# A change to a kernel

A Trainium2 kernel in raw Bass. Each change is traced through the code before it is run; then its result is given, and at the end why.

## The inputs

The reference program's inputs, by name, type and shape:

~~~text
x: float32 [32, 128, 128]
ctx_1024: float32 [32, 128, 128]
mask_BxS2_if1: int32 [32, 128]
mask_BxS2_ik1: int32 [32, 128]
L0_xattn_W0: float32 [128, 128]
L0_xattn_W1: float32 [128, 128]
L0_ffn_router_w: float32 [8, 128]
L0_ffn_w1: float32 [8, 512, 128]
L0_ffn_b1: float32 [8, 512]
L0_ffn_w2: float32 [8, 128, 512]
L0_ffn_b2: float32 [8, 128]
L1_xattn_Wq: float32 [128, 128]
L1_xattn_bq: float32 [128]
L1_xattn_Wk: float32 [128, 128]
L1_xattn_bk: float32 [128]
L1_xattn_Wv: float32 [128, 128]
L1_xattn_bv: float32 [128]
L1_xattn_Wp: float32 [128, 128]
L1_xattn_bp: float32 [128]
L1_ffn_router_w: float32 [8, 128]
L1_ffn_router_b: float32 [8]
L1_ffn_W: float32 [8, 128, 256]
L1_ffn_V: float32 [8, 128, 256]
L1_ffn_W_out: float32 [8, 256, 128]
L2_xattn_ln1_w: float32 [128]
L2_xattn_ln1_b: float32 [128]
L2_xattn_ln2_w: float32 [128]
L2_xattn_ln2_b: float32 [128]
L2_xattn_Wq: float32 [128, 1024]
L2_xattn_Wkv: float32 [128, 2048]
L2_xattn_Wo: float32 [1024, 128]
L2_ffn_gate_w: float32 [128, 8]
L2_ffn_gate_up_w: float32 [8, 128, 512]
L2_ffn_down_w: float32 [8, 256, 128]
L3_xattn_Wq_w: float32 [128, 128]
L3_xattn_Wq_b: float32 [128]
L3_xattn_Wk_w: float32 [128, 128]
L3_xattn_Wk_b: float32 [128]
L3_ffn_gate_w: float32 [128, 8]
L3_ffn_w1: float32 [8, 128, 512]
L3_ffn_b1: float32 [8, 512]
L3_ffn_w2: float32 [8, 512, 128]
L3_ffn_b2: float32 [8, 128]
~~~

## The kernel

This version passes the check below. Parts that the changes do not touch are left out, as marked.

~~~python
from contextlib import ExitStack
import itertools
import concourse.bass as bass
from concourse import mybir
import numpy as np
ALU = mybir.AluOpType
ACT = mybir.ActivationFunctionType
AX = mybir.AxisListType
F32 = mybir.dt.float32
BF16 = mybir.dt.bfloat16
I32 = mybir.dt.int32
U32 = mybir.dt.uint32
F32R = mybir.dt.float32r
F16 = mybir.dt.float16
P = 128
B = 32
G = 4
NG = B // G
E = 8
# ... lines 20 to 46 left out
    def __init__(self, counter, names, behind=0):
        self.base, self.names = counter.value + behind, names
        self.counter, self.seen = counter, 0
# ... lines 50 to 53 left out
    def at(self, turn, name):
        return turn * len(self.names) + (self.base + self.names.index(name) + 1)
    def close(self, turns):
        assert self.names == [] or (self.seen and self.seen % len(self.names) == 0), (self.seen, len(self.names))
        self.counter.value = self.base + turns * len(self.names)
# ... lines 59 to 61 left out
    def link(self, ins=None):
        self.eng.drain()
class Counter:
    def __init__(self, sem):
        self.sem, self.value = sem, 0
# ... lines 67 to 73 left out
        self.PE, self.ACT, self.DVE, self.POOL = (Steps(c, n, k) for c, n, k in zip(counters, (pe, act, dve, pool), behind))
# ... lines 75 to 77 left out
def build(nc, A, out):
    with ExitStack() as top:
# ... lines 80 to 87 left out
        def counter(name):
            return Counter(top.enter_context(nc.semaphore(name)))
        ps = top.enter_context(nc.psum_tensor("psum_banks", [P, 8, 512], F32))
        bank = [ps[:, i, :] for i in range(8)]
        X = sb("x_rows", [P, B, P])
# ... lines 93 to 106 left out
        ident = sb("ident", [P, P])
# ... lines 108 to 112 left out
        router = sb("router", [P, 4, E])
# ... lines 114 to 116 left out
        MX = sb("top_logits", [P, B, E])
        IX = sb("top_experts", [P, B, E])
        LG = sb("logits", [P, B, E])
# ... lines 120 to 160 left out
        act_done = counter("act_done")
        dve_done = counter("dve_done")
        pool_done = counter("pool_done")
# ... lines 164 to 195 left out
        latents_normed = counter("latents_normed")
        context_normed = counter("context_normed")
        latents_turned = counter("latents_turned")
        context_turned = counter("context_turned")
# ... lines 200 to 205 stand in the diff
        sums_turned = counter("sums_turned")
        sums_added = counter("sums_added")
        tail_stored = counter("tail_stored")
        tail_turned_made = counter("tail_turned_made")
        tail_kept = counter("tail_kept")
        logits_made = counter("logits_made")
        logits_read = counter("logits_read")
        y_turned = counter("y_turned")
        y_hi = counter("y_hi")
        y_kept = counter("y_kept")
        y_added = counter("y_added")
        pads_made = counter("pads_made")
        pads_stored = counter("pads_stored")
        hot_made = counter("hot_made")
        places_made = counter("places_made")
        places_read = counter("places_read")
# ... lines 222 to 241 left out
        def flat(ap):
            return ap.rearrange("p a d -> p (a d)")
# ... lines 244 to 253 left out
        with ExitStack() as ph:
            block = ph.enter_context(nc.Block())
            @block.sync
            def _(sp):
# ... lines 258 to 262 left out
                sp.dma_start(router[:, 0, :], A["L0_ffn_router_w"].rearrange("e h -> h e"), allow_slow_non_contiguous=True).then_inc(first_weights.sem, 16)
            @block.gpsimd
            def _(pool):
                for c in stream_counters:
                    pool.drain().then_inc(c[3].sem, 1)
                pool.memset(ident[:, :], 0.0).then_inc(pool_done.sem, 1)
                pool.wait_ge(pool_done.sem, 1)
# ... lines 270 to 277 left out
                pool.iota(row_number[:, :], [[P, B]], base=0, channel_multiplier=1, allow_small_or_imprecise_dtypes=True).then_inc(pool_done.sem, 1)
                pool.wait_ge(pool_done.sem, 2)
                pool.affine_select(out=tri[:, :], in_=tri[:, :], compare_op=ALU.is_gt, fill=0.0, base=0,
                                   pattern=[[1, P]], channel_multiplier=-1)
                for base, sign in ((0, 1), (7, -1)):
                    pool.affine_select(out=blocks[:, 0:P].rearrange("p (h c) -> p h c", c=8), in_=blocks[:, 0:P].rearrange("p (h c) -> p h c", c=8),
                                       compare_op=ALU.is_ge, fill=0.0, base=base, pattern=[[-8 * sign, 16], [0, 8]], channel_multiplier=sign)
                    pool.affine_select(out=blocks[:, P:P + 16], in_=blocks[:, P:P + 16], compare_op=ALU.is_ge, fill=0.0, base=base,
                                       pattern=[[-8 * sign, 16]], channel_multiplier=sign).then_inc(pool_done.sem, 1)
                    pool.wait_ge(pool_done.sem, 3 if sign == 1 else 4)
# ... lines 288 to 307 left out
        dve_done.value, pool_done.value = 1, 4
# ... lines 309 to 359 left out
        rows_loaded.value, weights_b.value = 16, 32
# ... lines 361 to 397 left out
        def norm_rows(dve, ch, i, tail, st, src, dst, signal, free=None):
# ... lines 399 to 435 left out
        def combine(dve, ch, g, layer):
            slots = CHOICES[layer]
            for k in range(slots):
                for j in range(G):
                    t = g * G + j
                    xt = flat(X[:, bass.ds(t, 1), :])
# ... lines 442 to 446 left out
        def tile_in(t):
            return lambda j: t[:, j, :]
# ... lines 449 to 455 left out
        def tail_norms(dve, ch, i, SS, st, T, taken=False):
# ... lines 457 to 464 left out
        def tail_dve(dve, ch, g, i, S, tl, logits_bank, hot=None):
            dve.wait_ge(S.pe.sem, S.PE.at(i, "logits"))
            lg, mx = (group(LG, g), group(MX, g)) if isinstance(g, int) else (tl["lg"], tl["mx"])
# ... lines 468 to 491 left out
            pe.wait_ge(S.act.sem, S.ACT.at(i, "tail_turned"))
# ... lines 493 to 522 left out
        def turn_group(pe, bank_, src):
            for j in range(G):
                ins = pe.transpose(bank_[:, j * P:(j + 1) * P], src(j), ident[:, :])
            return ins
        N = W * G
# ... lines 528 to 575 left out
        def count_group(pe, out_, chosen):
            def columns(hot, first, last):
                return hot[:, first:last, :].rearrange("p t e -> p (t e)")
            for k, hot in enumerate(chosen):
                pe.matmul(out_[:, 0:G * E], tri[:, :], columns(hot, 0, G), start=(k == 0), stop=True, skip_group_check=True)
                for d in range(1, G):
                    pe.matmul(out_[:, d * E:G * E], ones[:, :], columns(hot, 0, G - d), start=False, stop=True, skip_group_check=True)
                for j in range(G):
                    ins = pe.matmul(out_[:, G * E:(G + 1) * E], ones[:, :], columns(hot, j, j + 1), start=False, stop=True, skip_group_check=True)
            return ins
        def spread_first(pool, SS, i, w):
            pool.wait_ge(SS[w].act.sem, SS[w].ACT.at(i, "tail_kept"))
# ... lines 588 to 598 left out
        def attention_0():
            with ExitStack() as ph:
                SS = streams(pe=["turn_ctx", "keys"] + [f"{n}{h}" for h in range(2) for n in ("turn_u", "scores", "turn_p", "mixed")],
                             act=["ctx_turned", "keys_kept"] + [f"{n}{h}" for h in range(2) for n in ("u_turned", "exp", "p_turned")],
                             dve=["u_normed", "max0", "u_new", "max1"], pool=["x_and_u"])
                T = []
# ... lines 605 to 613 left out
                FIRST = streams(pe=["kv_in", "kv"], act=["ctx_kept", "k_exp"], dve=["k_less", "v_scaled", "kv_masked"], tail=False, behind=SS)
# ... lines 615 to 941 left out
        HEADS, HD = 16, 64
# ... lines 943 to 956 left out
        QUARTERS = 4
# ... lines 958 to 1164 left out
        def experts(layer):
# ... lines 1166 to 1178 left out
            with ExitStack() as ph:
# ... lines 1180 to 1309 left out
                def _(act):
# ... lines 1311 to 1329 left out
                    if fixed:
                        for whole, parts in HEAD_PARTS:
                            for n in range(QUARTERS):
                                own = slice(n * HEADS // QUARTERS, (n + 1) * HEADS // QUARTERS)
# ... lines 1334 to 1336 left out
                def _(dve):
# ... lines 1338 to 1344 left out
                    def step(k, u):
# ... lines 1346 to 1364 left out
                        if fixed and exists(k):
                            if k < QUARTERS * len(HEAD_PARTS):
                                whole, parts = HEAD_PARTS[k // QUARTERS]
                                n = k % QUARTERS
                                own = slice(n * HEADS // QUARTERS, (n + 1) * HEADS // QUARTERS)
# ... lines 1370 to 1472 left out
        def attention_1(layer_before):
            assert layer_before in SCATTERED
            with ExitStack() as ph:
                SS = streams(pe=["turn_u", "q", "turn_q", "out", "turn_o", "proj"],
                             act=["u_turned", "q_exp", "q_turned", "o_turned"],
                             dve=["u_normed", "q_less", "o"])
                T = []
# ... lines 1480 to 1570 left out
                def _(pe):
# ... lines 1572 to 1582 left out
                    def body(w, i, S, t):
# ... lines 1584 to 1602 left out
                        biased(A_, 3, tile_in(t["uT"]), wsmall[:, 5, :]).then_inc(S.pe.sem, S.PE.tick("proj"))
# ... lines 1604 to 1615 left out
        def attention_2(layer_before):
            assert layer_before in SCATTERED
            with ExitStack() as ph:
                ycopy = sb_in(ph, "y_turned_copy", [P, 4, P])
                yrows = sb_in(ph, "y_rows", [P, 4, 4 * P], F32R)
# ... lines 1621 to 1625 left out
                out_sums = carve(flat(Y1[:, :, :]), 20 * P + 2 * G * (P + 1), [P, 2 * P])
# ... lines 1627 to 1630 left out
                latents = sb_in(ph, "latents_normed", [P, G, P])
                context = sb_in(ph, "context_normed", [P, G, P])
                tails = [carve(flat(Y1[:, :, :]), 20 * P + k * G * (P + 1), [P, G, P + 1]) for k in range(2)]
                last_tails = [carve(flat(XN[:, :, :]), k * G * (P + 1), [P, G, P + 1]) for k in range(2)]
                tail_turned = sb_in(ph, "tail_turned2", [P, G, P])
# ... lines 1636 to 1639 left out
                lg, mx, ix = sb_in(ph, "lg2", [P, G, E]), sb_in(ph, "mx2", [P, G, E]), sb_in(ph, "ix2", [P, G, E], U32)
                lg_f = flat(LG[:, :, :])
                hot = lg_f[:, 0:2 * G * E].rearrange("p (k j e) -> p k j e", k=2, e=E)
                both = lg_f[:, 64:80].bitcast(BF16)
                ends = lg_f[:, 176:184]
                place = lg_f[:, 184:216].rearrange("p (j e) -> p j e", e=E)
# ... lines 1646 to 1650 left out
                UNITS = 4 * B
                PAIRS = B // 2
                CYCLE = 16
                FIRST, LAST = -3, UNITS + 1
                STEPS = LAST - FIRST + 1
                S_BANKS, T_BANK, Z_BANK, Q_BANK, Y_BANK = (0, 2), 4, 5, 6, 7
                PEs = Steps(pe_done, ["probs_turned_0", "scores", "queries", "probs_turned_1", "mixed", "out"])
                ACs = Steps(act_done, ["probs_hi_0", "mixed_hi", "queries_hi", "probs_hi_1", "exp"])
                D = Steps(dve_done, ["probs_lo_0", "inverse", "mixed_kept", "max", "queries_lo", "probs_lo_1"])
# ... lines 1660 to 1663 left out
                def _(sp):
# ... lines 1665 to 1678 left out
                    sp.wait_ge(rows_spread.sem, 16 * 2 * G * NG)
                    load_first_tiles(sp, 2)
                def at(S, m, name):
                    return S.at(m - FIRST, name)
                def there(n):
                    return not isinstance(n, int) or 0 <= n < UNITS
                def norm_there(i):
                    return not isinstance(i, int) or 0 <= i < NG - 1
                def tail_there(i):
                    return not isinstance(i, int) or 1 <= i < NG
                def spread_there(i):
# ... lines 1690 to 1695 stand in the diff
                    return last_spots if isinstance(n, int) and n == NG - 1 else spots
                def signal(eng, S, sem, name, ins):
                    (ins or eng.drain()).then_inc(sem.sem, S.tick(name))
                def all_steps(step):
                    def run(eng):
                        for m in range(FIRST, 2 * CYCLE):
                            step(eng, m // CYCLE, m % CYCLE)
                        with eng.Fori(2, NG - 1) as i:
# ... lines 1704 to 1714 left out
                def _(pool):
                    def copy(p, s, half):
                        def own(parts):
                            return parts.rearrange("p (r h q) -> p r h q", r=2, h=2)[:, :, half, :]
                        y = KVT[:, bass.ds(p * 2, 2), half * P:(half + 1) * P]
                        hi, lo = yparts[:, 2 * s, :], yparts[:, 2 * s + 1, :]
                        pool.tensor_copy(own(hi), y)
                        pool.tensor_copy(own(flat(ycopy[:, :, :])), y)
                        pool.drain()
                        pool.tensor_tensor(own(lo), y, own(hi.bitcast(F32)), ALU.subtract).then_inc(pool_done.sem, 1)
                    def norm_context(n):
# ... lines 1726 to 1731 left out
                        ins.then_inc(context_normed.sem, 1)
# ... lines 1733 to 1739 left out
                    def scale_rows(n, half, dst):
                        at_, own = bass.ds(n * G, G), slice(half * G, (half + 1) * G)
                        pool.tensor_copy(group_scale[:, 3 + half, :], scale_of[:, half, at_])
                        pool.drain()
                        pool.tensor_tensor(dst[:, :, :], X[:, at_, :], row_mv[:, own, 0:1].to_broadcast([P, G, P]), ALU.subtract)
                        pool.drain()
                        return pool.tensor_tensor(dst[:, :, :], dst[:, :, :], group_scale[:, 3 + half, :].unsqueeze(2).to_broadcast([P, G, P]), ALU.mult)
                    def norm_part(n, c):
                        if c in (1, 2):
                            if c == 1:
# ... lines 1750 to 1755 stand in the diff
                            else:
                                pool.drain()
                        if c == 5:
                            if not (isinstance(n, int) and n == 0):
                                pool.wait_ge(context_turned.sem, n)
                            norm_context(n)
                        if c == 9:
                            pool.wait_ge(scales_made.sem, n + 1)
                            if not (isinstance(n, int) and n == 0):
                                pool.wait_ge(latents_turned.sem, n)
                            scale_rows(n, 0, latents).then_inc(latents_normed.sem, 1)
                    def tail_part(n, c):
                        if c == 10:
                            pool.wait_ge(scales_made.sem, n + 3)
                            if not (isinstance(n, int) and n == 0):
                                pool.wait_ge(rows_spread.sem, n * (16 * 2 * G))
                            scale_rows(n, 1, tails[0][:, :, 0:P]).then_inc(tail_ready.sem, 1)
# ... lines 1773 to 1778 stand in the diff
                    SPREAD = {3: (0, 1), 4: (2,), 6: (3, 4), 7: (5, 6), 8: (7,)}
                    def step(eng, i, c):
                        p, s, u, m = place_of(i, c)
                        ins = None
                        if there(m + 1):
                            k = (u + 1) % 2
                            pool.wait_ge(dve_done.sem, at(D, m, "inverse"))
                            ins = pool.tensor_tensor(probs[:, k, :, :], probs[:, k, :, :], rinv[:, k, :].unsqueeze(2).to_broadcast([P, 4, 256]), ALU.mult)
                        signal(pool, SCALED, probs_scaled, "scaled", ins)
                        if norm_there(i):
                            norm_part(i + 1, c)
                        if tail_there(i):
                            tail_part(i - 1, c)
                        if spread_there(i) and not (isinstance(i, int) and i == NG) and c in SPREAD:
# ... lines 1793 to 1799 stand in the diff
                    norm_context(0)
                    pool.wait_ge(turned_kept.sem, 2)
                    copy(0, 0, 0)
                    copy(0, 0, 1)
                    all_steps(step)(pool)
                    spread(NG - 2, range(2 * G))
                    spread(NG - 1, range(2 * G))
                def pe_step(pe, i, c):
# ... lines 1808 to 1812 left out
                    def turn_probs(c):
                        if not there(m):
                            return None
                        for h in range(4):
                            ins = pe.transpose(bank[T_BANK][:, h * P:(h + 1) * P], probs[:, par, h, c * P:(c + 1) * P], ident[:, :])
                        return ins
                    if isinstance(m, int) and m == FIRST:
                        pe.wait_ge(dve_done.sem, D.base)
                    else:
                        pe.wait_ge(dve_done.sem, at(D, m - 1, "probs_lo_1"))
# ... lines 1823 to 1828 stand in the diff
                            for h in range(2):
                                for k, (q, y) in enumerate(PARTS):
# ... lines 1831 to 1848 stand in the diff
                            pe.wait_ge(pool_done.sem, p3 * 2 + (pool_done.value + 2))
                        for h in range(2):
                            for k, (w, y) in enumerate(PARTS):
                                latents_of = yparts[:, 2 * s3 + y, :].rearrange("p (r h q) -> p r h q", r=2, h=2)[:, :, 1, :]
                                ins = pe.matmul(bank[Q_BANK][:, h * 256:(h + 1) * 256].rearrange("p (r q) -> p r q", r=2), wqk_parts[w][:, 2 * u3 + h, :], latents_of,
                                                start=(k == 0), stop=(k == 2))
                    signal(pe, PEs, pe_done, "queries", ins)
                    if there(m):
                        pe.wait_ge(dve_done.sem, at(D, m, "probs_lo_0"))
                    signal(pe, PEs, pe_done, "probs_turned_1", turn_probs(1))
                    ins = None
                    if there(m - 1):
                        pe.wait_ge(dve_done.sem, at(D, m, "mixed_kept"))
                        for r in range(2):
                            for k in range(2):
                                for n, (y, x) in enumerate(PARTS):
                                    ins = pe.matmul(bank[Z_BANK][:, r * 256:(r + 1) * 256], yrows[:, 2 * s1 + y, (2 * r + k) * P:(2 * r + k + 1) * P],
# ... lines 1866 to 1868 left out
                    if there(m - 2):
                        pe.wait_ge(dve_done.sem, at(D, m, "mixed_kept"))
                        if u0 == 0 and not (isinstance(p0, int) and p0 == 0):
                            pe.wait_ge(y_added.sem, p0 + y_added.value)
                        for h in range(2):
                            for k, (w, x) in enumerate(PARTS):
                                rows_of_head = mixed[x][:, par, :].rearrange("p (r h q) -> p r h q", r=2, h=2)[:, :, h, :]
# ... lines 1876 to 1911 stand in the diff
                    act.activation(KVT[:, bass.ds(n * G, G), dst:dst + P], bank[bank_][:, :].rearrange("p (j d) -> p j d", d=P), ACT.Identity,
                                   scale=cols[:, at_:at_ + 1], bias=cols[:, at_ + 1:at_ + 2]).then_inc(turned_kept.sem, 1)
                def roots(act, own, which):
                    act.wait_ge(spread_known.sem, spread_known.value + which)
# ... lines 1916 to 1926 stand in the diff
                    def keep(n, made, bank_, dst, name):
                        ins = None
                        if there(n):
                            act.wait_ge(pe_done.sem, at(PEs, m, made))
# ... lines 1931 to 1950 stand in the diff
                    if there(m + 2):
                        act.wait_ge(dve_done.sem, at(D, m, "max"))
                        for h in range(4):
# ... lines 1954 to 1966 stand in the diff
                    ch.link(ins)
                def aggregate(dve, ch, halves):
# ... lines 1969 to 1980 left out
                def keep_scales(dve, ch, *groups):
                    for half, n in enumerate(groups):
                        if n is not None:
# ... lines 1984 to 1994 stand in the diff
                    if c == 13:
                        for j in range(G):
                            ins = dve.max_index(ix[:, j, :], mx[:, j, :], lg[:, j, :])
                        ch.link(ins)
                    if c == 14:
                        dve.tensor_copy(flat(group(MX, n)), flat(mx[:, :, :]))
                        for k in range(2):
                            dve.tensor_scalar(rows_of(n)[k].bitcast(U32)[:, :, P], row_number[:, bass.ds(n * G, G)], 2.0, float(k), ALU.mult, ALU.add)
# ... lines 2003 to 2012 stand in the diff
                    dve.tensor_copy(to[:, :, :], spot_f[:, :, :]).then_inc(positions_made.sem, 1)
                def mix(dve, ch):
# ... lines 2015 to 2019 left out
                def side_work(dve, ch, i, c):
                    if c == 3 and norm_there(i):
# ... lines 2022 to 2039 left out
                def dve_step(dve, ch, i, c):
                    p, s, u, m = place_of(i, c)
                    par = u % 2
                    def keep_rest(n, hi_made, bank_, hi, lo, name):
                        ins = None
                        if there(n):
                            dve.wait_ge(act_done.sem, at(ACs, m, hi_made))
# ... lines 2047 to 2052 left out
                    if there(m + 1):
                        k = (u + 1) % 2
                        dve.wait_ge(act_done.sem, at(ACs, m - 1, "exp"))
                        ins = dve.reciprocal(rinv[:, k, :], sums[:, k, :])
                    signal(dve, D, dve_done, "inverse", ins)
                    keep_rest(m - 2, "mixed_hi", Z_BANK, mixed[0][:, par, :], mixed[1][:, par, :], "mixed_kept")
                    ins = None
                    if there(m + 2):
# ... lines 2061 to 2073 stand in the diff
                    pe.wait_ge(context_normed.sem, 1)
                    turn_group(pe, bank[Q_BANK], tile_in(context)).then_inc(context_turned.sem, 1)
                    pe.wait_ge(latents_normed.sem, 1)
# ... lines 2077 to 2091 stand in the diff
                    keep_turned(act, 0, Q_BANK, context_turned, 0, 2)
                    roots(act, slice(0, 2 * G), 1)
# ... lines 2094 to 2100 stand in the diff
                @block.vector
                def _(dve):
                    ch = Chain(dve)
                    dve.tensor_scalar(region, iota8[:, :], float(REGION), None, ALU.mult)
                    ch.link(dve.memset(row_mv[:, :, :], 1.0))
                    ch.link(dve.tensor_copy(ends, region))
                    dve.wait_ge(pairs_staged.sem, 16)
                    for k in range(2):
                        for j in range(G):
                            xt = x_tile(0)(j)
                            ins = dve.scalar_tensor_tensor(xt, staged[:, j, k, :], WT[:, k, j:j + 1], xt, ALU.mult, ALU.add)
                        ch.link()
                    dve.sem_inc(pairs_combined.sem, 1)
# ... lines 2114 to 2118 left out
                    for j in range(G):
                        ins = dve.tensor_scalar(latents[:, j, :], x_tile(0)(j), row_mv[:, j, 0:1], row_rstd[:, j:j + 1], ALU.subtract, ALU.mult)
                    ins.then_inc(latents_normed.sem, 1)
# ... lines 2122 to 2128 stand in the diff
                    dve.tensor_scalar(row_work[:, 0, G:2 * G], row_mv[:, G:2 * G, 1], EPS, -0.5, ALU.add, ALU.mult).then_inc(spread_known.sem, 1)
                    dve.wait_ge(roots_made.sem, roots_made.value + 2)
                    refine(dve, ch, 1)
                    for k in range(2):
                        for j in range(G):
# ... lines 2134 to 2141 stand in the diff
                    tile_tables(dve, ch, TILES_TOP2, ends, region, marks, scratch)
                    ch.link()
                    dve.tensor_tensor(scratch[:, 0, 0:B], MX[:, :, 1], MX[:, :, 0], ALU.subtract).then_inc(leads_made.sem, 1)
                    mix(dve, ch)
                for c in (spread_known, roots_made):
                    c.value += 2
                tables_made.value += 1
# ... lines 2149 to 2156 stand in the diff
            with ExitStack() as ph:
                SS = streams(pe=["k", "turn_u", "q", "scores", "turn_p", "mixed"],
                             act=["k_kept", "u_turned", "q_kept", "exp", "p_turned"], dve=["u_normed", "max"])
                T = []
# ... lines 2161 to 2170 left out
                place = sb_in(ph, "place3", [P, N, E])
                ends, region = sb_in(ph, "ends3", [P, E]), sb_in(ph, "region3", [P, E])
# ... lines 2173 to 2189 left out
                def _(pool):
                    for i in range(TURNS):
                        for w in range(W):
                            pool.wait_ge(SS[w].act.sem, SS[w].ACT.at(i, "tail_kept"))
                            pool.wait_ge(positions_made.sem, NG + i * W + w + 1)
# ... lines 2195 to 2197 left out
                def _(pe):
                    def body(w, i, S, t):
# ... lines 2200 to 2204 left out
                        turn_group(pe, B_, tile_in(t["u"])).then_inc(S.pe.sem, S.PE.tick("turn_u"))
# ... lines 2206 to 2215 left out
                        pe.wait_ge(S.act.sem, S.ACT.at(i, "exp"))
                        turn_group(pe, B_, tile_in(t["probs"])).then_inc(S.pe.sem, S.PE.tick("turn_p"))
# ... lines 2218 to 2224 left out
                    def counted(i, w):
                        pe.wait_ge(SS[w].dve.sem, SS[w].DVE.at(i, "logits_kept"))
                        count_group(pe, T[w]["B"], [hot[:, w * G:(w + 1) * G, :]]).then_inc(places_made.sem, 1)
# ... lines 2228 to 2233 left out
                def _(act):
                    def body(w, i, S, t):
# ... lines 2236 to 2242 left out
                        act.copy(flat(t["uT"][:, :, :]), B_[:, :]).then_inc(S.act.sem, S.ACT.tick("u_turned"))
# ... lines 2244 to 2250 left out
                        ins.then_inc(S.act.sem, S.ACT.tick("exp"))
# ... lines 2252 to 2263 left out
                def _(dve):
                    ch = Chain(dve)
                    def body(w, i, S, t):
# ... lines 2267 to 2271 left out
                        dve.wait_ge(S.act.sem, S.ACT.at(i, "exp"))
# ... lines 2273 to 2275 left out
                        for j in range(G):
                            xt = x_tile(g)(j)
# ... lines 2278 to 2281 left out
                    def placed(i, w):
                        own, B_ = slice(w * G, (w + 1) * G), T[w]["B"]
# ... lines 2284 to 2339 left out
~~~

## The check

Each version is built for the chip and then run in the instruction-level simulator with its race detector on. The run must end, and the outputs must be finite and agree with the reference within bounds. A version can fail by a data race, a semaphore race, a deadlock, NaN or inf, wrong values, a read of memory that it has not written, or a refusal by the build. The simulator fills memory that was never written with NaN and refuses most reads of bytes that still belong to an earlier tile.

## Change 1, to the kernel above

~~~diff
--- before.py
+++ after.py
@@ -200,6 +200,7 @@
         turned_kept = counter("turned_kept")
         scales_made = counter("scales_made")
         tail_ready = counter("tail_ready")
+        tail_copied = counter("tail_copied")
         ctx_put_away = counter("ctx_put_away")
         ctx_back = counter("ctx_back")
         parts_hi = counter("head_parts_hi")
@@ -1690,6 +1691,12 @@
                     return not isinstance(i, int) or 2 <= i <= NG
                 def sums_there(i, c):
                     return not isinstance(i, int) or 0 <= i * 2 + (0 if c == 3 else 1) - 1 < PAIRS - 1
+                def next_pair_there(m, u):
+                    return there(m + 8 - u)
+                def side_bank(u):
+                    return S_BANKS[1 - u % 2]
+                def rows_bank(u):
+                    return S_BANKS[1 - u % 2] + 1
                 def rows_of(n):
                     return last_tails if isinstance(n, int) and n == NG - 1 else tails
                 def spots_of(n):
@@ -1750,6 +1757,7 @@
                                 pool.wait_ge(pairs_staged.sem, n * 16 + 16)
                             elif not isinstance(n, int):
                                 pool.wait_ge(positions_made.sem, n - 2)
+                                pool.wait_ge(tail_copied.sem, n - 2)
                             ins = add_pairs(n, c - 1)
                             if c == 2:
                                 ins.then_inc(pairs_combined.sem, 1)
@@ -1773,6 +1781,8 @@
                     def spread(n, which):
                         if which[0] == 0 and isinstance(n, int):
                             pool.wait_ge(positions_made.sem, n + 1)
+                            if n < NG - 1:
+                                pool.wait_ge(tail_copied.sem, n + 1)
                         for x in which:
                             k, j = x // G, x % G
                             pool.indirect_dma_start(xb, bass.IndirectOffsetOnAxis(ap=spots_of(n)[:, k, j:j + 1], axis=0), rows_of(n)[k][:, j, :], None).then_inc(rows_spread.sem, 16)
@@ -1793,7 +1803,7 @@
                             spread(i - 2, SPREAD[c])
                         if u in (0, 4) and there(m) and not (isinstance(p, int) and p + 1 >= PAIRS):
                             if u == 0:
-                                pool.wait_ge(y_turned.sem, p + (y_turned.value + 1))
+                                pool.wait_ge(y_turned.sem, p * 2 + (y_turned.value + 2))
                             if c >= 8:
                                 pool.wait_ge(turned_kept.sem, i * 2 + (3 if u == 0 else 4))
                             copy(p + 1, 1 - s, u // 4)
@@ -1823,6 +1833,20 @@
                     if there(m):
                         pe.wait_ge(probs_scaled.sem, at(SCALED, m - 1, "scaled"))
                     signal(pe, PEs, pe_done, "probs_turned_0", turn_probs(0))
+                    if c in (7, 11) and norm_there(i):
+                        pe.wait_ge(turned_kept.sem, i * 2 + (3 if c == 7 else 4))
+                    if c == 12 and tail_there(i):
+                        pe.wait_ge(tail_kept.sem, i)
+                    if c == 13 and tail_there(i):
+                        pe.wait_ge(logits_read.sem, i)
+                    if c == 0 and spread_there(i) and there(m + 2):
+                        pe.wait_ge(places_read.sem, i - 1)
+                    if c in (4, 15) and sums_there(i, c - 1):
+                        pe.wait_ge(sums_added.sem, i * 2 + (0 if c == 4 else 1))
+                    if u == 6 and there(m + 2):
+                        pe.wait_ge(y_kept.sem, p * 2 + (y_kept.value + 3))
+                    if u == 0 and there(m):
+                        pe.wait_ge(y_kept.sem, p * 2 + (y_kept.value + 2))
                     ins = None
                     if there(m + 2):
                         for r in range(2):
@@ -1831,18 +1855,32 @@
                                     ins = pe.matmul(bank[S_BANKS[par] + r][:, h * 256:(h + 1) * 256], queries[q][:, h, r, :], yparts[:, 2 * s2 + y, r * 256:(r + 1) * 256],
                                                     start=(k == 0), stop=(k == 2))
                     signal(pe, PEs, pe_done, "scores", ins)
-                    if u == 6 and there(m + 2):
-                        pe.wait_ge(y_kept.sem, p + (y_kept.value + 2))
-                    if c in (7, 11) and norm_there(i):
-                        pe.wait_ge(turned_kept.sem, i * 2 + (3 if c == 7 else 4))
+                    if (c in (6, 10) and norm_there(i)) or (c in (11, 12, 15) and tail_there(i)) or (u in (5, 7) and next_pair_there(m, u)) or (c in (3, 14) and sums_there(i, c)):
+                        if not (isinstance(m, int) and m == FIRST):
+                            pe.wait_ge(act_done.sem, at(ACs, m - 1, "exp"))
+                    if u in (5, 7) and next_pair_there(m, u):
+                        r = (u - 5) // 2
+                        if u == 5:
+                            pe.wait_ge(pool_done.sem, p * 2 + (pool_done.value + 4))
+                        for k in range(2):
+                            ins = pe.transpose(bank[rows_bank(u)][:, k * P:(k + 1) * P], ycopy[:, 2 * r + k, :], ident[:, :])
+                        ins.then_inc(y_turned.sem, 1)
+                    if c == 6 and norm_there(i):
+                        pe.wait_ge(context_normed.sem, i + 2)
+                        turn_group(pe, bank[side_bank(u)], tile_in(context)).then_inc(context_turned.sem, 1)
+                    if c == 10 and norm_there(i):
+                        pe.wait_ge(latents_normed.sem, i + 2)
+                        turn_group(pe, bank[side_bank(u)], tile_in(latents)).then_inc(latents_turned.sem, 1)
+                    if c == 11 and tail_there(i):
+                        pe.wait_ge(tail_ready.sem, i)
+                        turn_group(pe, bank[side_bank(u)], tile_in(tails[0][:, :, 0:P])).then_inc(tail_turned_made.sem, 1)
                     if c == 12 and tail_there(i):
-                        pe.wait_ge(tail_kept.sem, i)
-                    if c == 13 and tail_there(i):
-                        pe.wait_ge(logits_read.sem, i)
-                    if c == 0 and spread_there(i) and there(m + 3):
-                        pe.wait_ge(places_read.sem, i - 1)
-                    if c in (4, 15) and sums_there(i, c - 1):
-                        pe.wait_ge(sums_added.sem, i * 2 + (0 if c == 4 else 1))
+                        tail_logits(pe, side_bank(u))
+                    if c == 15 and tail_there(i):
+                        pe.wait_ge(hot_made.sem, i)
+                        count_rows(pe, side_bank(u))
+                    if c in (3, 14) and sums_there(i, c):
+                        turn_sums(pe, i * 2 + (0 if c == 3 else 1), side_bank(u))
                     ins = None
                     if there(m + 3):
                         if u3 == 0:
@@ -1876,36 +1914,16 @@
                                 ins = pe.matmul(bank[Y_BANK][:, 0:2 * P].rearrange("p (r q) -> p r q", r=2), wvo_parts[w][:, 2 * u0 + h, :], rows_of_head,
                                                 start=(u0 == 0 and h == 0 and k == 0), stop=(u0 == 7 and h == 1 and k == 2), skip_group_check=True)
                     signal(pe, PEs, pe_done, "out", ins)
-                    if (c in (6, 10) and norm_there(i)) or (c in (11, 12, 15) and tail_there(i)) or (u == 5 and there(m + 3)) or (c in (3, 14) and sums_there(i, c)):
-                        pe.wait_ge(dve_done.sem, at(D, m, "queries_lo"))
-                    if u == 5 and there(m + 3):
-                        turn_group(pe, bank[Q_BANK], tile_in(ycopy)).then_inc(y_turned.sem, 1)
-                    if c in (3, 14) and sums_there(i, c):
-                        turn_sums(pe, i * 2 + (0 if c == 3 else 1))
-                    if c == 6 and norm_there(i):
-                        pe.wait_ge(context_normed.sem, i + 2)
-                        turn_group(pe, bank[Q_BANK], tile_in(context)).then_inc(context_turned.sem, 1)
-                    if c == 10 and norm_there(i):
-                        pe.wait_ge(latents_normed.sem, i + 2)
-                        turn_group(pe, bank[Q_BANK], tile_in(latents)).then_inc(latents_turned.sem, 1)
-                    if c == 11 and tail_there(i):
-                        pe.wait_ge(tail_ready.sem, i)
-                        turn_group(pe, bank[Q_BANK], tile_in(tails[0][:, :, 0:P])).then_inc(tail_turned_made.sem, 1)
-                    if c == 12 and tail_there(i):
-                        tail_logits(pe)
-                    if c == 15 and tail_there(i):
-                        pe.wait_ge(hot_made.sem, i)
-                        count_rows(pe)
-                def turn_sums(pe, pairs):
+                def turn_sums(pe, pairs, bank_):
                     pe.wait_ge(y_added.sem, pairs + y_added.value)
                     for r in range(2):
-                        ins = pe.transpose(bank[Q_BANK][:, r * P:(r + 1) * P], out_sums[:, r * P:(r + 1) * P], ident[:, :])
+                        ins = pe.transpose(bank[bank_][:, r * P:(r + 1) * P], out_sums[:, r * P:(r + 1) * P], ident[:, :])
                     ins.then_inc(sums_turned.sem, 1)
-                def count_rows(pe):
-                    count_group(pe, bank[Q_BANK], [both.rearrange("p (t e) -> p t e", e=E)]).then_inc(places_made.sem, 1)
-                def tail_logits(pe):
+                def count_rows(pe, bank_):
+                    count_group(pe, bank[bank_], [both.rearrange("p (t e) -> p t e", e=E)]).then_inc(places_made.sem, 1)
+                def tail_logits(pe, bank_):
                     for j in range(G):
-                        ins = pe.matmul(bank[Q_BANK][:, j * E:(j + 1) * E], tail_turned[:, j, :], router[:, 2, :], start=True, stop=True)
+                        ins = pe.matmul(bank[bank_][:, j * E:(j + 1) * E], tail_turned[:, j, :], router[:, 2, :], start=True, stop=True)
                     ins.then_inc(logits_made.sem, 1)
                 def keep_turned(act, n, bank_, src, dst, at_):
                     act.wait_ge(src.sem, n + 1)
@@ -1916,11 +1934,9 @@
                     act.activation(row_work[:, 2, own], row_work[:, 0, own], ACT.Ln, scale=-2.0)
                     act.drain()
                     act.activation(row_rstd[:, own], row_work[:, 2, own], ACT.Exp, scale=-0.5).then_inc(roots_made.sem, 1)
-                def keep_tail(act, n):
+                def keep_tail(act, n, bank_):
                     act.wait_ge(tail_turned_made.sem, n + 1)
-                    if not (isinstance(n, int) and n == NG - 1):
-                        act.copy(tails[1][:, :, 0:P], tails[0][:, :, 0:P])
-                    act.copy(flat(tail_turned[:, :, :]), bank[Q_BANK][:, :]).then_inc(tail_kept.sem, 1)
+                    act.copy(flat(tail_turned[:, :, :]), bank[bank_][:, :]).then_inc(tail_kept.sem, 1)
                 def act_step(act, i, c):
                     p, s, u, m = place_of(i, c)
                     par = u % 2
@@ -1931,20 +1947,21 @@
                             ins = act.copy(dst, bank[bank_][:, :])
                         signal(act, ACs, act_done, name, ins)
                     keep(m, "probs_turned_0", T_BANK, probsT[0][:, par, 0, :], "probs_hi_0")
-                    if c == 7 and norm_there(i):
-                        keep_turned(act, i + 1, Q_BANK, context_turned, 0, 2)
-                    if c == 11 and norm_there(i):
-                        keep_turned(act, i + 1, Q_BANK, latents_turned, P, 4)
-                    if c == 12 and tail_there(i):
-                        keep_tail(act, i - 1)
                     ins = None
                     if there(m - 2):
                         act.wait_ge(pe_done.sem, at(PEs, m - 1, "mixed"))
                         ins = act.copy(mixed[0][:, par, :], bank[Z_BANK][:, :])
                     signal(act, ACs, act_done, "mixed_hi", ins)
-                    if u == 6 and there(m + 2):
-                        act.wait_ge(y_turned.sem, p + (y_turned.value + 2))
-                        act.copy(yrows[:, 2 * (1 - s), :], bank[Q_BANK][:, :]).then_inc(y_hi.sem, 1)
+                    if u in (5, 7) and next_pair_there(m, u):
+                        r = (u - 5) // 2
+                        act.wait_ge(y_turned.sem, p * 2 + (y_turned.value + 3 + r))
+                        act.copy(yrows[:, 2 * (1 - s), r * 256:(r + 1) * 256], bank[rows_bank(u)][:, 0:256]).then_inc(y_hi.sem, 1)
+                    if c == 6 and norm_there(i):
+                        keep_turned(act, i + 1, side_bank(u), context_turned, 0, 2)
+                    if c == 10 and norm_there(i):
+                        keep_turned(act, i + 1, side_bank(u), latents_turned, P, 4)
+                    if c == 11 and tail_there(i):
+                        keep_tail(act, i - 1, side_bank(u))
                     keep(m + 3, "queries", Q_BANK, queries[0][:, :, :, :].rearrange("p h r q -> p (h r q)"), "queries_hi")
                     keep(m, "probs_turned_1", T_BANK, probsT[0][:, par, 1, :], "probs_hi_1")
                     ins = None
@@ -1954,13 +1971,15 @@
                             ins = act.activation(probs[:, par, h, :], bank[S_BANKS[par] + h // 2][:, (h % 2) * 256:(h % 2 + 1) * 256], ACT.Exp,
                                                  bias=nmax[:, par, h:h + 1], accum_out=sums[:, par, h:h + 1])
                     signal(act, ACs, act_done, "exp", ins)
+                    if c == 12 and tail_there(i):
+                        act.copy(tails[1][:, :, 0:P], tails[0][:, :, 0:P]).then_inc(tail_copied.sem, 1)
                 def keep_sums(dve, p, m):
                     dve.wait_ge(pe_done.sem, at(PEs, m - 1, "out"))
                     dve.tensor_copy(out_sums[:, :], bank[Y_BANK][:, 0:2 * P]).then_inc(y_added.sem, 1)
-                def add_sums(dve, pairs):
+                def add_sums(dve, pairs, bank_):
                     dve.wait_ge(sums_turned.sem, pairs)
                     xt = flat(X[:, bass.ds((pairs - 1) * 2, 2), :])
-                    dve.tensor_tensor(xt, xt, bank[Q_BANK][:, 0:2 * P], ALU.add).then_inc(sums_added.sem, 1)
+                    dve.tensor_tensor(xt, xt, bank[bank_][:, 0:2 * P], ALU.add).then_inc(sums_added.sem, 1)
                 def row_stats(dve, ch, n, half):
                     for j in range(G):
                         ins = dve.bn_stats(row_stats_[:, half, j, :], x_tile(n)(j))
@@ -1984,11 +2003,16 @@
                             dve.tensor_copy(scale_of[:, half, bass.ds(n * G, G)], row_rstd[:, half * G:(half + 1) * G])
                     ch.link()
                     dve.sem_inc(scales_made.sem, 1)
+                def read_logits(dve, n, bank_):
+                    dve.wait_ge(logits_made.sem, n + 1)
+                    dve.tensor_copy(flat(lg[:, :, :]), bank[bank_][:, 0:G * E]).then_inc(logits_read.sem, 1)
+                def read_places(dve, ch, n, bank_):
+                    dve.wait_ge(places_made.sem, n + 1)
+                    ch.link(dve.tensor_tensor(place[:, :, :], bank[bank_][:, 0:G * E].rearrange("p (j e) -> p j e", e=E), ends.unsqueeze(1).to_broadcast([P, G, E]), ALU.add))
+                    dve.tensor_tensor(ends, ends, bank[bank_][:, G * E:(G + 1) * E], ALU.add).then_inc(places_read.sem, 1)
                 def tail_part(dve, ch, n, c):
                     if c == 12:
-                        dve.wait_ge(logits_made.sem, n + 1)
-                        ch.link(dve.tensor_copy(flat(lg[:, :, :]), bank[Q_BANK][:, 0:G * E]))
-                        dve.sem_inc(logits_read.sem, 1)
+                        ch.link()
                         for j in range(G):
                             ins = dve.max(mx[:, j, :], lg[:, j, :])
                         ch.link(ins)
@@ -2003,10 +2027,6 @@
                             ins = dve.tensor_tensor(hot[:, k, :, :], ix[:, :, k:k + 1].to_broadcast([P, G, E]), iota8[:, :].unsqueeze(1).to_broadcast([P, G, E]), ALU.is_equal)
                         ch.link(ins)
                         dve.tensor_tensor(both, lg_f[:, 0:G * E], lg_f[:, G * E:2 * G * E], ALU.add).then_inc(hot_made.sem, 1)
-                    if c == 15:
-                        dve.wait_ge(places_made.sem, n + 1)
-                        ch.link(dve.tensor_tensor(place[:, :, :], bank[Q_BANK][:, 0:G * E].rearrange("p (j e) -> p j e", e=E), ends.unsqueeze(1).to_broadcast([P, G, E]), ALU.add))
-                        dve.tensor_tensor(ends, ends, bank[Q_BANK][:, G * E:(G + 1) * E], ALU.add).then_inc(places_read.sem, 1)
                 def positions(dve, ch, to):
                     ch.link(dve.tensor_tensor(hot[:, :, :, :], hot[:, :, :, :], place[:, :, :].unsqueeze(1).to_broadcast([P, 2, G, E]), ALU.mult))
                     ch.link(dve.tensor_reduce(spot_f[:, :, :], hot[:, :, :, :], AX.X, ALU.add))
@@ -2061,13 +2081,19 @@
                         dve.wait_ge(pe_done.sem, at(PEs, m, "scores"))
                         ins = dve.tensor_reduce(nmax[:, par, :], ps[:, S_BANKS[par]:S_BANKS[par] + 2, :].rearrange("p r (h k) -> p (r h) k", k=256), AX.X, ALU.max, negate=True)
                     signal(dve, D, dve_done, "max", ins)
-                    if u == 6 and there(m + 2):
-                        dve.wait_ge(y_hi.sem, p + (y_hi.value + 2))
-                        dve.tensor_tensor(yrows[:, 2 * (1 - s) + 1, :], bank[Q_BANK][:, :], yrows[:, 2 * (1 - s), :].bitcast(F32), ALU.subtract).then_inc(y_kept.sem, 1)
+                    if c == 12 and tail_there(i):
+                        read_logits(dve, i - 1, side_bank(u))
+                    if c == 15 and tail_there(i):
+                        read_places(dve, ch, i - 1, side_bank(u))
+                    if c in (3, 14) and sums_there(i, c):
+                        add_sums(dve, i * 2 + (0 if c == 3 else 1), side_bank(u))
+                    if u in (5, 7) and next_pair_there(m, u):
+                        r = (u - 5) // 2
+                        dve.wait_ge(y_hi.sem, p * 2 + (y_hi.value + 3 + r))
+                        own = slice(r * 256, (r + 1) * 256)
+                        dve.tensor_tensor(yrows[:, 2 * (1 - s) + 1, own], bank[rows_bank(u)][:, 0:256], yrows[:, 2 * (1 - s), own].bitcast(F32), ALU.subtract).then_inc(y_kept.sem, 1)
                     keep_rest(m + 3, "queries_hi", Q_BANK, *(q[:, :, :, :].rearrange("p h r q -> p (h r q)") for q in queries), "queries_lo")
                     keep_rest(m, "probs_hi_1", T_BANK, probsT[0][:, par, 1, :], probsT[1][:, par, 1, :], "probs_lo_1")
-                    if c in (3, 14) and sums_there(i, c):
-                        add_sums(dve, i * 2 + (0 if c == 3 else 1))
                     side_work(dve, ch, i, c)
                 @block.tensor
                 def _(pe):
@@ -2077,15 +2103,15 @@
                     turn_group(pe, bank[Z_BANK], tile_in(latents)).then_inc(latents_turned.sem, 1)
                     pe.wait_ge(turned_kept.sem, 2)
                     all_steps(pe_step)(pe)
-                    turn_sums(pe, PAIRS)
+                    turn_sums(pe, PAIRS, Q_BANK)
                     pe.wait_ge(tail_ready.sem, NG)
                     pe.wait_ge(places_read.sem, NG - 1)
                     turn_group(pe, bank[Q_BANK], tile_in(last_tails[0][:, :, 0:P])).then_inc(tail_turned_made.sem, 1)
                     pe.wait_ge(tail_kept.sem, NG)
-                    tail_logits(pe)
+                    tail_logits(pe, Q_BANK)
                     pe.wait_ge(logits_read.sem, NG)
                     pe.wait_ge(hot_made.sem, NG)
-                    count_rows(pe)
+                    count_rows(pe, Q_BANK)
                 @block.scalar
                 def _(act):
                     act.preload_act_table_set("natural_log_exp_and_others")
@@ -2094,7 +2120,7 @@
                     keep_turned(act, 0, Z_BANK, latents_turned, P, 4)
                     all_steps(act_step)(act)
                     roots(act, slice(G, 2 * G), 2)
-                    keep_tail(act, NG - 1)
+                    keep_tail(act, NG - 1, Q_BANK)
                     place_pads(act, range(E // 2, E), 0)
                     act.wait_ge(leads_made.sem, 1)
                     act.activation(scratch[:, 0, 0:B], scratch[:, 0, 0:B], ACT.Exp).then_inc(leads_exp.sem, 1)
@@ -2122,7 +2148,7 @@
                     dve.sem_inc(scales_made.sem, 1)
                     all_steps(lambda eng, i, c: dve_step(eng, ch, i, c))(dve)
                     keep_sums(dve, PAIRS, LAST + 1)
-                    add_sums(dve, PAIRS)
+                    add_sums(dve, PAIRS, Q_BANK)
                     ch.link()
                     row_stats(dve, ch, NG - 1, 1)
                     aggregate(dve, ch, [1])
@@ -2134,8 +2160,10 @@
                             ins = dve.tensor_scalar(last_tails[k][:, j, 0:P], x_tile(NG - 1)(j), row_mv[:, G + j, 0:1], row_rstd[:, G + j:G + j + 1], ALU.subtract, ALU.mult)
                         if k == 0:
                             ins.then_inc(tail_ready.sem, 1)
-                    for c in range(12, 16):
+                    read_logits(dve, NG - 1, Q_BANK)
+                    for c in range(12, 15):
                         tail_part(dve, ch, NG - 1, c)
+                    read_places(dve, ch, NG - 1, Q_BANK)
                     ch.link()
                     dve.tensor_copy(pad_at, ends[0:1, :]).then_inc(ends_known.sem, 1)
                     positions(dve, ch, last_spots)
@@ -2149,8 +2177,9 @@
                 for c in (PEs, ACs, D, SCALED):
                     c.close(STEPS)
                 pool_done.value += 2 * PAIRS
-                for c in (y_turned, y_hi, y_kept, y_added):
-                    c.value += PAIRS
+                for c in (y_turned, y_hi, y_kept):
+                    c.value += 2 * PAIRS
+                y_added.value += PAIRS
                 weights_a.value += 16
         def attention_3(layer_before):
             SCALE = float(P) ** -0.5
~~~

### Trace

1. Hunks in order.
- New semaphore `tail_copied`.
- Helpers `next_pair_there`, `side_bank` (bank 2 for even u, 0 for odd), `rows_bank` (bank 3 or 1).
- Pool: `tail_copied` waits in `norm_part` c==2 and in `spread`; `y_turned` wait becomes `p * 2 + 2`.
- PE: side waits move before scores; side transposes and matmuls move from Q_BANK (6) to side banks between scores and queries; `ycopy` is turned in halves at u=5 and u=7.
- The `queries_lo` wait goes; `turn_sums`, `count_rows`, `tail_logits` and `keep_tail` take a bank.
- ACT: the y copy is halved; keeps move to c=6, 10, 11; the tails copy moves to c==12 after exp.
- DVE: `add_sums`, `read_logits` and `read_places` move before `queries_lo`; y subtraction is halved.
- Prologue and epilogue pass Z_BANK or Q_BANK; y counters close by 2*PAIRS, `y_added` by PAIRS.

2. Is the side bank free when PE writes it? In step m, scores of unit m+2 go to `S_BANKS[par]`, so the other pair of banks holds unit m+1. Those were read by DVE max and ACT exp in step m-1. PE waits `at(ACs, m - 1, "exp")`, and exp itself waited for max. The condition lists c in 6,10 / 11,12,15 / u in 5,7 / 3,14, every side job. At m=-3 (i=-1, c=13, u=5) the wait is skipped; bank 1 has held no scores, and the prologue used Q and Z. For m=-1 (u=7), bank 1 holds unit 0's scores, and the wait names step -2's exp. Writes into the banks are ordered.

3. Is each side result read before the next scores overwrite it?
- c=3: bank 0, c=4 scores bank 0, after `sums_added` 2i.
- c=14: bank 2, c=15 scores bank 2, after 2i+1.
- c=6: bank 2, c=7 waits `turned_kept` 2i+3; initial 2 plus 2i plus 1 matches.
- c=10: bank 2, c=11 waits 2i+4.
- c=11: bank 0, c=12 waits `tail_kept` i.
- c=12: bank 2, c=13 waits `logits_read` i.
- c=15: bank 0, next c=0 waits `places_read` i-1 if `there(m + 2)`. At i=8, m=128, that is false and no scores are issued.
All seven are covered.

4. The y halves. At u=5 and 7, par is 1, so rows bank is 1. `next_pair_there(-3, 5)` is there(0), true; at m=125 and 127 it is there(128), false: 16 pairs, 32 increments, matching `2 * PAIRS`. For p=-1, ACT waits 1 then 2, DVE the same. At u==6, m=-2, PE waits `y_kept` 1 before scores into banks 0 and 1; at u==0, m=0, it waits 2. Middle p=5: u=5 gives 13 and u=6 waits 13; u=7 gives 14 and p=6,u=0 waits 14. The first mixed matmul of the new pair is at u=1, after both halves. The columns also agree: `ycopy[:, 2 * r + k]` lands at r*256+k*128 of yrows.

5. Can yrows slot 1-s be overwritten while read? Its old pair is last read by mixed of m-1 at u=0. ACT writes at u=5 after waiting for PE "mixed" of m-1. For `ycopy`, Pool at p, u=0 waits 2p+2, meaning both transposes of pair p. PE at u=5 waits `pool_done` 2p+4: prologue 2 plus 2(p+1) copies. The u=7 transposes read what the same wait covered. The overwrite question closes on `y_turned`.

6. Do ACT and DVE meet in one PSUM bank? y: DVE waits `y_hi` before reading bank 1. At c=15 DVE reads bank 0 for places while ACT may read bank 1; different banks. DVE max and ACT exp of step m use banks 2,3 for odd u, side work 0,1; for even u the reverse. The Trainium skill's PSUM page makes any two engines on one bank and quadrant at the same time a collision, reads included; none shares one here without a wait between.

7. Q_BANK without side work: queries of m+3 need step m-1's `queries_lo`. PE waits `probs_lo_1` of m-1, a later increment in D's order. At m=-3 it waited `turned_kept` 2. In the epilogue `turn_sums(PAIRS, Q_BANK)` follows the last queries at m=124, long read. `tail_ready` NG follows DVE's `add_sums`, so the next Q transpose is ordered.

8. Tails copy. ACT now copies tails[0] to tails[1] at c==12, i=1..7, seven increments. Spread n at i=n+2 needs n+1. Symbolic i: Pool at c==2 has n=i+1 and waits n-2=i-1, before c=3. For i=7 `norm_there` is false, but spread(5) is an int and waits 6; spread(6) waits 7; spread(7) reads `last_tails`, which DVE fills for both k. Does Pool rewrite tails[0] too early? At c==10 it waits all earlier `rows_spread`, whose DMAs were issued after `tail_copied`. Does ACT overwrite tails[1] under a DMA? Its c=11 `keep_tail` waited `tail_turned_made`, following `tail_ready`, following that same full `rows_spread` wait. Both sides hold; the skill's DMA page requires exactly the completion count.

9. Cycles from the earlier position? PE mid-step m waits exp m-1, and Pool results of c=5, 9, 10 for c=6, 10, 11. ACT reaches side keeps after `mixed_hi`, which needs PE mixed of m-1. DVE reaches its side reads after max, which needs PE scores of m. PE's later waits `probs_lo_0` and `mixed_kept` precede max in DVE. `tail_kept` at c=12 comes from ACT step 11, `hot_made` at c=15 from DVE side work of c=14, and y_kept from step u-1. `y_added` is needed by PE's out at u=2 of each pair through its carry-over, so it comes no later than the step before turning. `scales_made` comes from `side_work`, left out; if it were set only in step 10 after `probs_lo_1`, PE step 10 would block. Those lines cannot be judged here.

10. DVE hazards. `read_logits` writes lg, then c==12 begins with `ch.link()`, a drain, before `dve.max`. `read_places` drains between reading `ends` for place and updating it. The epilogue calls `read_logits`, parts 12 to 14, then `read_places`; counts reach NG on all three semaphores. `add_sums` at c=3 now precedes two keep_rest stages and still precedes `side_work`. X slices are unchanged.

11. Accumulation bits: `count_group` starts only its first matmul; the skill says that clears the whole 2 KiB bank on the quadrants written, so columns 32 to 39 overwrite old scores in bank 0. Each scores half finishes its group before the next start. New operands are legal: PE writes PSUM; ACT and DVE read one PSUM input each; Pool touches none.

12. Weighing: no fault appears in printed lines. The riskiest new access is the u=7 transpose into bank 1, closed by the exp wait before it and by `y_kept` 2p+2 at u==0 after it. Remaining doubt is the hidden timing of `scales_made` and the hidden lines of `norm_context`, where a deadlock would be the form. The forecast is a pass.

Verdict before the run: it passes the check (chance of passing: 80 in 100).

### Result

The version passed the check.

## Why change 1 passed

A near version failed with a data race:

~~~text
RaceCondition: Single-core race (core 0)
READ(y_turned_copy) without proper synchronization with prior op WRITE(y_turned_copy) which is Pool instruction #225, but this READ is only synchronized with Pool instructions through #223.
Prior Instruction I-6961 :  PL TensorCopy out=[dt.float32@y_turned_copy_set:[[512, 128], [256, 2], [1, 128]]] in=[dt.float32@expert_w_b_set:[[8224, 128], [256, 2], [1, 128]]] 
[cut]
~~~

From that version to this one:

~~~diff
--- before.py
+++ after.py
@@ -1758,4 +1758,5 @@
                             elif not isinstance(n, int):
                                 pool.wait_ge(positions_made.sem, n - 2)
+                                pool.wait_ge(tail_copied.sem, n - 2)
                             ins = add_pairs(n, c - 1)
                             if c == 2:
@@ -1781,6 +1782,6 @@
                         if which[0] == 0 and isinstance(n, int):
                             pool.wait_ge(positions_made.sem, n + 1)
-                        if which[0] == 0 and not (isinstance(n, int) and n == NG - 1):
-                            pool.wait_ge(tail_copied.sem, n + 1)
+                            if n < NG - 1:
+                                pool.wait_ge(tail_copied.sem, n + 1)
                         for x in which:
                             k, j = x // G, x % G
@@ -1860,4 +1861,6 @@
                     if u in (5, 7) and next_pair_there(m, u):
                         r = (u - 5) // 2
+                        if u == 5:
+                            pe.wait_ge(pool_done.sem, p * 2 + (pool_done.value + 4))
                         for k in range(2):
                             ins = pe.transpose(bank[rows_bank(u)][:, k * P:(k + 1) * P], ycopy[:, 2 * r + k, :], ident[:, :])
~~~

The easiest break is the read of `ycopy` at u=5. The old code turned `ycopy` at the end of the step, after the queries. When `u3 == 0` the queries wait for `p3 * 2 + (pool_done.value + 2)`; at u=5, `p3` is p+1, so this is 2p+4 above `pool_done.value`. That earlier wait on PE's own queue protected the transposes.

The change moves the transposes ahead of the queries, so that wait now comes too late for them. `pe.wait_ge(pool_done.sem, p * 2 + (pool_done.value + 4))` restores the same threshold in front of them. Two copies come from the prologue and two from each of p=-1's successors through p, 2 + 2(p+1) in all. Each increment sits on the subtraction, behind `pool.drain()` and the write of `ycopy`. The u=7 transposes follow on the same engine and read the same pair.

The near version lacks exactly this line. Its message names a WRITE of `y_turned_copy` by Pool instruction #225 and a READ synchronized only through #223. The message does not print the reader; it is likely PE's transpose. The near version's two differing `tail_copied` placements do not concern that buffer.

The deciding rule, that a read needs a wait reaching its producer on another engine, comes from the message and the code. The pass settles nothing about the chip.

The trace in hindsight. Step 5 decided it: "PE at u=5 waits `pool_done` 2p+4: prologue 2 plus 2(p+1) copies", which recounts correctly and covers u=7. It did not say that the queries' wait used to do this work. Step 12 ranked the u=7 bank access as riskiest.

One false detail, in step 8: "Spread n at i=n+2". For n=6 that is i=8, which `not (isinstance(i, int) and i == NG)` excludes; `spread(NG - 2, range(2 * G))` issues it after the loop. The wait for 7 is still right.

Step 9 rests on the left-out `side_work` for `scales_made`, and step 12 adds the left-out lines of `norm_context`. The result settles both deadlock doubts in the simulator.

To carry over. When a read is moved earlier on an engine's queue, check whether a wait belonging to the work it now precedes was what ordered it after its producer, and whether the same threshold now stands before it.
